# A change to a kernel

A Trainium2 kernel in raw Bass. Each change is traced through the code before it is run; then its result is given, and at the end why.

## The inputs

From the reference program:

~~~python
kernel_name = 'mk_macaron_d1_jaxref_r8_0ca6c4'
~~~

The reference program's inputs, by name, type and shape:

~~~text
L0_attn_x: float32 [8, 512, 128]
L0_attn_Wq: float32 [128, 128]
L0_attn_bq: float32 [128]
L0_attn_Wk: float32 [128, 128]
L0_attn_bk: float32 [128]
L0_attn_Wv: float32 [128, 128]
L0_attn_bv: float32 [128]
L0_attn_gamma: float32 [128]
L0_attn_beta: float32 [128]
L0_ffn_ln_gamma: float32 [128]
L0_ffn_ln_beta: float32 [128]
L0_ffn_router_w: float32 [8, 128]
L0_ffn_gate_up_w: float32 [8, 768, 128]
L0_ffn_down_w: float32 [8, 128, 384]
L0_ffn_shared_gate_up_w: float32 [256, 128]
L0_ffn_shared_down_w: float32 [128, 128]
~~~

## The kernel

This version passes the check below. Parts that the changes do not touch are left out, as marked.

~~~python
import itertools
from collections import namedtuple
from contextlib import ExitStack
import concourse.bass as bass
from concourse import mybir
F32 = mybir.dt.float32
BF16 = mybir.dt.bfloat16
I32 = mybir.dt.int32
ALU = mybir.AluOpType
ACT = mybir.ActivationFunctionType
AX_X = mybir.AxisListType.X
P = 128
D = 128
NT = 32
TB = 4
STEPS = 8
GROUPS = ((3, 3, 2), (7, 1))
LISTS = ((2, 3, 6, 8), (3, 5, 6, 7, 8))
NG = sum(len(g) for g in GROUPS)
FIRST_CHAINS = (0, 1, 2, 3, 5, 8)
LATE = (3,)
EMPTY_AT = ()
RING, XRING = STEPS, 4
NE = 8
FF = 384
FC = FF // P
XW = D + 1
RESULTS = 2 * NT * P
YB = 12
EPS = 1e-5
SCALE = 128 ** -0.5
SLOPE = 0.01
TAKEN = -3.0e38
TAKEN_BELOW = -2.9e38
RSQRT_SEED = float(0x5F3759DF)
KTOP = 32
NSTEP = 3
def sums(counts):
    return tuple(itertools.accumulate(counts, initial=0))
SPARE = NE - 1
Phase = namedtuple("Phase", "layer group steps at lo hi blocks first last")
def phases():
    group = 0
    for layer in range(2):
        for lo, end in itertools.pairwise(sums(GROUPS[layer])):
            listed, at = 0, lo
            for to in (n for n in LISTS[layer] if lo < n <= end):
# ... lines 48 to 52 left out
PHASE = tuple(phases())
PHASES = len(PHASE)
FLUSHES = sums(p.last for p in PHASE)
FIRST = sums(p.blocks for p in PHASE)
STEPS_OF = tuple(p.steps for p in PHASE if p.last)
REGION = tuple(TB * n * P + P for n in STEPS_OF)
ROWS = tuple(NE * r + SPARE * P for r in REGION)
ROW0 = sums(ROWS)
GROUP_ROWS = -(-ROW0[-1] // NG)
MOST_B = max(p.blocks for p in PHASE)
Turn = namedtuple("Turn", "a A J p mixed searched routed")
def turns():
    searched = [[None] * EMPTY_AT.count(s) + [s] for s in range(STEPS)]
    a = [None, None, *itertools.chain(*searched), None, None]
    of = [(a[n], a[n - 1], a[n - 2], None if n + 1 == len(a) or a[n + 1] in LATE else a[n + 1]) for n in range(2, len(a))]
    for n, t in enumerate(of):
        yield Turn(*t, *(sum(u[k] is not None for u in of[:n + 1]) for k in (1, 0, 2)))
TURNS = tuple(turns())
ALONE = (0,) + LATE
LAST_G = STEPS_OF[-1]
RUNS = (0, FIRST[len(LISTS[0])], FIRST[-1])
WEAVE = {
    "sp": """
        8 3 2 14 2 2 8 5 35 z1 8 50 z1 7 26 z2 58 5 10 2 4 60 4 2 z1 6 z1 2 z1 3 z6""",
    "pe": """
        z4 1 2 1 1 z1 1 2 z4 1 3 3 z1 2 4 2 9 z1 1 4 2 4 z1 1 4 3 4 z1 2 4 2 4 z1 2 106 3 z1 3 z1 17 3 z1 3 3 3 4 12 3 z1 3 6 1 7 12 4 3 8 z1 21 3 z1 3 z1 3 4
        7 z2 1 z1 3 4 z1 4 z1 3 4 11 1 z1 1 z1 1 1 z5 3 1 3 z1 1 3 4 z1 3 z1 3 4 12 1 z1 1 z1 3 4 z1 4 z1 3 2 8 z2 2 z2 2 19 4 3 6 z1 23 4 3 2 z2""",
    "act": """
        z11 1 2 1 z4 2 2 z6 1 z4 1 5 3 3 z4 6 3 z4 1 4 3 z4 1 6 3 1 11 4 66 z3 3 2 z1 3 9 z3 3 3 z5 1 2 3 9 z3 3 3 z5 3 z4 1 5 10 z3 3 3 2 z4 1 z3 17 z3 3 3
        z1 2 z1 2 5 z8 3 z1 1 z1 2 z8 6 z1 3 8 z8 2 1 1 z1 1 z8 1 z2 1 z7 2 z1 2 z1 1 2 z8 5 z1 3 9 z8 3 z1 1 z1 2 z8 6 z1 3 7 z14 2 1 10 z3 4 3 3 z4 15 2 1
        z1 3 3 3 7 5 6""",
    "dve": """
        z51 1 z3 1 z1 1 z6 1 z14 1 z7 1 z2 1 z1 1 z68 2 z9 1 z7 1 z13 1 z9 1 z4 1 z1 1 z10 1 z14 1 z13 2 z4 1 z1 1 z10 1 z10 1 z4 1 z1 1 z5 1 z2 18 z3 1 z5 1
        z4 1 z7 1 z11 1 1 z1 1 z3 1 z2 1 z3 1 z9 1 z8 1 z11 1 z4 1 z4 1 z3 1 z3 1 z3 1 z7 1 z13 1 1 1 z4 1 z4 1 z7 1 z6 1 z3 1 z9 1 z17 1 z12 1 z3 1 1 z5 1
        z12 1 z3 1 z3 1 z1 1 z6 1 z5 1 z8 1 z13 1 z28 1 z3 1 z4 1 z5 1 z7 1 z7 1 1 z89 2 z9 1 z32 1 z3 1 z4 1 z4 1 z8 1 z3 1 z4 1 z13 1 z40 1 1 1 z5 1 z6 1
        z46 1 z17 1 z2 1 z4 1 z10 1 z2 1 1 z23 1 z1 1 z19 1 1 z2 1 z14 4 z25 1 z16 2 z5 2 z2 30 z7 2 z7 2 z7 3 z7 2 z7 1 z7 1 z8""",
    "pool": """
        z20 1 1 z2 1 z1 1 z2 2 2 z2 4 z1 2 z1 2 z1 3 2 z1 1 z1 2 z1 2 1 1 2 z1 2 2 2 2 z1 4 4 4 4 4 3 5 z1 2 4 4 4 2 2 z1 28 18 6 z1 4 z1 4 z1 2 2 z1 6 8 z1 2
        2 z2 2 1 z2 1 z8 6 4 z1 2 2 2 z2 2 2 z1 6 z1 2 2 1 z5 1 z2 1 5 z1 2 4 2 z1 8 z1 2 2 4 2 z1 1 5 z3 2 6 3 5 z1 4 4""",
}
VALUES, AFTER, AFTER_LATE, PICKS, SHARED, SHARED_LATE = 9, 13, 12, 19, 26, 31
def block_parts(ahead=True):
    for e in range(NE):
        yield e, 4
    for lo, hi in itertools.pairwise(RUNS):
        down = lo
        if ahead:
            yield lo, 0
        for B in range(lo, hi):
            if not ahead:
                yield B, 0
            elif B + 1 < hi:
                yield B + 1, 0
            yield B, 1
            if B > lo and B in FIRST:
                yield B - 1, 3
                down = B
            yield B, 2
            upto = B if B + 1 in FIRST else B - 1
            while down < upto:
                yield down, 3
                down += 1
        yield hi - 1, 3
class Weave:
    def __init__(self, name, kinds, make, ahead=True):
        counts = [[0] * int(w[1:]) if w[0] == "z" else [int(w)] for w in WEAVE[name].split()]
        self.counts = itertools.chain(*counts)
        self.parts = (p for p in block_parts(ahead) if p[1] in kinds)
        self.make = make
    def __call__(self):
        for _ in range(next(self.counts)):
            self.make(*next(self.parts))
    def rest(self):
        assert next(self.counts, None) is None
        for p in self.parts:
            self.make(*p)
def macaron(nc, x, wq, bq, wk, bk, wv, bv, ga, ba, gf, bf, rw, guw, dnw, sguw, sdnw, out, xs, yt):
    ctx = ExitStack()
    with ctx:
        def sb(name, shape, dt=F32):
            return ctx.enter_context(nc.sbuf_tensor(name, shape, dt))
        def sem(name):
            return ctx.enter_context(nc.semaphore(name))
        def bank(name):
            return ctx.enter_context(nc.psum_tensor(name, [P, TB, P], F32))
        ps_g = bank("ps_g0"), bank("ps_g1")
        ps_u, ps_h = bank("ps_u"), bank("ps_h")
        ps_x, ps_y = bank("ps_x"), bank("ps_y")
        w0, w1 = bank("w0"), bank("w1")
        weight_banks = ps_g[0], ps_u, ps_h, ps_x, ps_y, ps_g[1]
        ps_lg = w1[:, 0, 0:TB * NE].rearrange("p (t e) -> p t e", e=NE)
        ps_pf = w1[:, 1, 0:(TB + 1) * NE].rearrange("p (t e) -> p t e", e=NE)
        def ff(t):
            return t[:, 0:FC, :].rearrange("p c f -> p (c f)")
        ident = sb("ident", [P, P])
        upper = sb("upper", [P, P], BF16)
        ones = sb("ones", [P, P], BF16)
        one_f = sb("one_f", [P, P])
        first_w = sb("first_w", [P, NE])
        region0 = sb("region0", [P, NG, NE])
        blk_no = sb("blk_no", [P, MOST_B])
        blk_row = sb("blk_row", [P, MOST_B])
        result_no = sb("result_no", [P, NT, 2], I32)
        pads = sb("pads", [P, NE + SPARE, XW])
        ga_b, ba_b, bv_b = (sb(n, [P, D]) for n in ("ga_b", "ba_b", "bv_b"))
        bq_c, bk_c, gf_c, bf_c = (sb(n, [P, 1]) for n in ("bq_c", "bk_c", "gf_c", "bf_c"))
        raw_gu = sb("raw_gu", [P, NE, 2 * FC, D])
        raw_dn = sb("raw_dn", [P, NE, FF])
        raw_sm = sb("raw_sm", [P, 6, P])
        raw_rw = sb("raw_rw", [NE, D])
        gu_t = sb("gu_t", [P, NE, 2 * FF])
        dn_t = sb("dn_t", [P, NE, FF])
        sm_t = sb("sm_t", [P, 6, P])
        rw_t = sb("rw_t", [P, NE])
        sg_t, su_t, sd_t, wq_t, wk_t, wv_t = (sm_t[:, n, :] for n in range(6))
        xres = sb("xres", [P, NT, D])
        lg_all = sb("lg_all", [P, NT, NE])
        oh_all = sb("oh_all", [P, 2, NT, NE])
        m1_all = sb("m1_all", [P, NT])
        gates = sb("gates", [P, 2, NT])
        run = sb("run", [P, NE])
        bn6 = sb("bn6", [P, NT, 6])
        mv = sb("mv", [P, NT, 2])
        var_e = sb("var_e", [P, NT])
        rstd = sb("rstd", [P, NT])
        nw_t = sb("nw_t", [P, NT])
        nmr = sb("nmr", [P, NT])
        zz = [sb(f"zz{n}", [P, TB, 2, XW]) for n in range(RING)]
        nz_t = sb("nz_t", [P, TB, P])
        sel = sb("sel", [P, 2 * TB + 1, NE], BF16)
        pos = sb("pos", [P, TB, NE])
        r8 = sb("r8", [P, TB, NE])
        r8b = sb("r8b", [P, TB, NE])
        r16 = sb("r16", [P, 2, TB, NE])
        f4 = sb("f4", [P, TB])
        s_idx = [sb(f"s_idx{n}", [P, 2, TB], I32) for n in range(RING)]
        sg = sb("sg", [P, TB * P])
        sh = sb("sh", [P, TB, P])
        yg = [sb(f"yg{n}", [P, TB, 2, D]) for n in range(2)]
        raw_gu_row = raw_gu[:].rearrange("p e c d -> p (e c d)")
        ends_of_yg = sums([TB * 2 * D] * LAST_G)
        yg_last = [raw_gu_row[:, lo:lo + TB * 2 * D].rearrange("p (t c d) -> p t c d", c=2, d=D) for lo in ends_of_yg[:-1]]
        blocks_at = sums([ends_of_yg[-1], 4 * FF, YB * D])[1:]
        h_t = raw_gu_row[:, blocks_at[0]:blocks_at[1]].rearrange("p (k f) -> p k f", k=4)
        yb = raw_gu_row[:, blocks_at[1]:blocks_at[2]].rearrange("p (k d) -> p k d", k=YB)
        xn = [sb(f"xn{n}", [P, TB, D]) for n in range(XRING)]
        xn_t = sb("xn_t", [P, TB, P])
        q_t = sb("q_t", [P, TB, P])
        k_t = sb("k_t", [P, TB, P])
        v = sb("v", [P, TB, D])
        sc = sb("sc", [P, TB, P])
        top = sb("top", [P, TB, KTOP])
        wk_s = sb("wk_s", [P, TB, P])
        nmax = sb("nmax", [P, TB])
        ex = sb("ex", [P, TB, P])
        pr = sb("pr", [P, TB, P])
        psum_p = sb("psum_p", [P, TB])
        rinv = sb("rinv", [P, TB])
        pr_t = sb("pr_t", [P, TB, P])
        o = sb("o", [P, TB, D])
        rr = sb("rr", [P, TB, D])
        rn = sb("rn", [P, TB, D])
        gt = sb("gt", [P, NT, NE])
        g4 = sb("g4", [P, 6, NT])
        cnt = sb("cnt", [P, NE], I32)
        full = sb("full", [P, NE], I32)
        nbk = sb("nbk", [P, NE])
        more = sb("more", [P, NE])
        skip = sb("skip", [P, NE])
        skip_of = sb("skip_of", [P, NE])
        lead = sb("lead", [P, 1])
        listed = sb("listed", [P, NE + 1])
        bend = sb("bend", [P, NE])
        upto = sb("upto", [P, NE + 1])
        cmpb = sb("cmpb", [P, MOST_B, NE])
        cmpb2 = sb("cmpb2", [P, MOST_B, NE])
        be = sb("be", [P, MOST_B])
        bs = sb("bs", [P, MOST_B])
        tab_w = sb("tab_w", [P, FIRST[-1]], I32)
        tab_r = sb("tab_r", [P, FIRST[-1]], I32)
        ends = sb("ends", [P, NG * NE], I32)
        xin = sb("xin", [P, 4, XW])
        idx = sb("idx", [P, YB], I32)
        ws = raw_dn[:].rearrange("p (k e) f -> p k (e f)", k=4)
        x_t = sb("x_t", [P, 2, P])
        sil = sb("sil", [P, 3, FF])
        ld_f, ld_c, ld_sm, ld_qkv, ld_dn = (sem(n) for n in ("ld_f", "ld_c", "ld_sm", "ld_qkv", "ld_dn"))
        ld_gu = [sem(f"ld_gu{n}") for n in range(2)]
        ld_x = [sem(f"ld_x{n}") for n in range(len(FIRST_CHAINS) - 1)]
        cst, pc, pad_z = sem("cst"), sem("pc"), sem("pad_z")
        wt_ps, wt_a, wt_v, wq_ps, wq_v = (sem(n) for n in ("wt_ps", "wt_a", "wt_v", "wq_ps", "wq_v"))
        bn1, ag1, bn2, ag2, bn3, ag3, nw, nw2, nd = (sem(n) for n in ("bn1", "ag1", "bn2", "ag2", "bn3", "ag3", "nw", "nw2", "nd"))
        z_done, ids = sem("z_done"), sem("ids")
        nzT_ps, nzT_sb, lg_ps, lg_sb = (sem(n) for n in ("nzT_ps", "nzT_sb", "lg_ps", "lg_sb"))
        shG, shU, sg_done, shh, shD, xr_done = (sem(n) for n in ("shG", "shU", "sg_done", "shh", "shD", "xr_done"))
        rc, sel_done, pf_ps = (sem(n) for n in ("rc", "sel_done", "pf_ps"))
        scat = [sem(f"scat{n}") for n in range(RING)]
        tl, tl_e, bl, ended, tab, gts, run0, padded = (
            sem(n) for n in ("tl", "tl_e", "bl", "ended", "tab", "gts", "run0", "padded"))
        cb = sem("cb")
        yld = [sem(f"yld{n}") for n in range(2)]
        yld_last = [[sem(f"yld_last{n}_{h}") for h in range(2)] for n in range(LAST_G)]
        xn_done, xnT_ps, xnT_sb, q_ps, q_sb, k_ps, k_sb, v_ps, v_sb = (
            sem(n) for n in ("xn_done", "xnT_ps", "xnT_sb", "q_ps", "q_sb", "k_ps", "k_sb", "v_ps", "v_sb"))
        s_ps, sc_sb, tk, nm_done, ex_done, pr_done, ri_done, prT_ps, prT_sb, o_ps = (
            sem(n) for n in ("s_ps", "sc_sb", "tk", "nm_done", "ex_done", "pr_done", "ri_done", "prT_ps", "prT_sb", "o_ps"))
        o_sb = sem("o_sb")
        lr_done, rr_done, rn_done, rg_done, x2_done = (sem(n) for n in ("lr_done", "rr_done", "rn_done", "rg_done", "x2_done"))
        out_st, spare = sem("out_st"), sem("spare")
        passed = {e: sem(f"passed_{n}") for e, n in (
            (nc.vector.engine, "dve"), (nc.gpsimd.engine, "pool"), (nc.sync.engine, "sp"))}
        xin_ld = [sem(f"xin_ld{k}") for k in range(4)]
        ws_ld = [sem(f"ws_ld{k}") for k in range(4)]
        yst = [sem(f"yst{k}") for k in range(YB)]
        xT_ps, xT_sb, g_ps, u_ps, sil_done, h_done, y_ps, y_sb, idx_cp = (
            sem(n) for n in ("xT_ps", "xT_sb", "g_ps", "u_ps", "sil_done", "h_done", "y_ps", "y_sb", "idx_cp"))
        CREDITS = [(xT_ps, 4), (idx_cp, 4), (xT_sb, 3), (g_ps, 5), (u_ps, 4), (sil_done, 4), (h_done, 5),
                   (y_ps, 8), (y_sb, 6), (shh, 1), (xr_done, 1), (prT_sb, 1), (pr_done, TB), (ex_done, TB),
                   (nm_done, 1), (o_ps, 1), (o_sb, 1), (v_sb, 1), (x2_done, 1), (rn_done, TB), (cb, 2 * 2 * TB)]
        ctx.enter_context(nc.allow_low_precision(reason="rows' numbers are whole and below 2**24, exact in float32"))
        block = ctx.enter_context(nc.Block())
        N_NW = 3 + 3 * NSTEP
        FIRST_NORMS = len(FIRST_CHAINS) - 1
        ROUTE_AT, AFTER_AT = TB, 2 * TB
        N_PICK = 11
        N_ROWS = 4
        N_RC = N_PICK + N_ROWS
        N_TOP = 2 * TB * (KTOP // 8)
        N_SCAT = 2 * TB * 16
        N_CB = 2 * TB
        def apart(eng):
            eng.sem_inc(passed[eng.engine], 1)
        chain_alone, chain_at, rows_before = {}, {}, {}
        c, n_x, n_z = FIRST_NORMS, 0, STEPS
        def alone(p):
            nonlocal c, n_x
            rows_before[c], chain_alone[p] = (n_x, n_z), c
            c, n_x = c + 1, n_x + 1
        for s, f in enumerate(TURNS):
            if f.a in ALONE:
                alone(f.a)
            if f.p is not None or f.J is not None:
                rows_before[c], chain_at[s] = (n_x, n_z), c
                c, n_x, n_z = c + 1, n_x + (f.p is not None), n_z + (f.J is not None)
        ps_us = (ps_u, ps_h)
        def stored_by(B, k):
            return 16 * len(range(k, B, YB))
        def last_results(eng, n, h):
            tile, k = (PHASE[-1].lo + n) * TB, h * (TB // 2)
            rows = yt[2 * P * (tile + k):2 * P * (tile + k + TB // 2)].rearrange("(t p c) d -> p t c d", p=P, c=2)
            eng.dma_start(yg_last[n][:, k:k + TB // 2], rows).then_inc(yld_last[n][h], 16)
        def last_output(eng, n, h):
            tile = (PHASE[-1].lo + n) * TB + h * (TB // 2)
            eng.wait_ge(cb, (STEPS + PHASE[-1].lo + n) * N_CB + 2 * N_CB + (h + 1) * TB)
            eng.dma_start(out[tile:tile + TB // 2].rearrange("t p d -> p t d"), xres[:, tile:tile + TB // 2, :]).then_inc(out_st, 16)
        @block.sync
        def _(sp):
            for s, n in CREDITS:
                sp.sem_inc(s, n)
            def tokens(lo, hi, s):
                sp.dma_start(xres[:, lo:hi, :], x[lo:hi].rearrange("t p d -> p t d")).then_inc(s, 16)
            chains = list(itertools.pairwise(FIRST_CHAINS))
            for n, (lo, hi) in enumerate(chains[:3]):
                tokens(lo * TB, hi * TB, ld_x[n])
            sp.wait_ge(ld_sm, 16 * 3)
            half = NE // 2
            sp.dma_start(raw_gu[:, 0:half], guw[0:half].rearrange("e (c p) d -> p e c d", p=P)).then_inc(ld_gu[0], 16)
            sp.dma_start(raw_dn[:], dnw.rearrange("e p f -> p e f")).then_inc(ld_dn, 16)
            for n, (lo, hi) in enumerate(chains[3:], 3):
                tokens(lo * TB, hi * TB, ld_x[n])
                if n == 3:
                    sp.dma_start(raw_gu[:, half:], guw[half:].rearrange("e (c p) d -> p e c d", p=P)).then_inc(ld_gu[1], 16)
            def fill_spare(g):
                at = ROW0[g] + NE * REGION[g]
                sp.dma_start(xs[at:at + SPARE * P].rearrange("(s p) d -> p s d", p=P), pads[:, NE:, :]).then_inc(spare, 16)
                turn()
            rows, offs = {}, {}
            def several(table, at, n, most):
                _, r = nc.values_load_multi_w_load_instructions(table[0:1, bass.ds(at, n)], [mybir.EngineType.SP], min_val=0, max_val=most,
                                                                skip_runtime_bounds_check_because="the tables are made on the chip from counts within these bounds")
                return r
            def bisect(B):
                return sum(B >= f for f in FIRST) - 1
            def begin(ph):
                sp.wait_ge(tab, ph + 1)
                apart(sp)
                if PHASE[ph].last:
                    sp.wait_ge(padded, FLUSHES[ph + 1] * (16 * NE))
                    apart(sp)
                    sp.wait_ge(spare, 16 * (PHASE[ph].group + 1))
                    apart(sp)
                for J in range(PHASE[ph].at, PHASE[ph].hi):
                    R = PHASE[ph].layer * STEPS + J
                    sp.wait_ge(scat[R % RING], (R // RING + 1) * N_SCAT)
                    apart(sp)
            def read(B, table, regs, most):
                many = min(4, FIRST[bisect(B) + 1] - B)
                regs.update(enumerate(several(table, B, many, most), B))
            def slot(B, part):
                k = B % 4
                ph = bisect(B)
                if part == 0:
                    if B == 0:
                        sp.wait_ge(wt_a, 1 + 2 * NE)
                        sp.wait_ge(wt_v, 1 + NE)
                    if B == FIRST[ph]:
                        begin(ph)
                        read(B, tab_r, rows, ROW0[-1] - P)
                    sp.wait_ge(idx_cp, B + 1)
                    sp.dma_start(xin[:, k, :], xs[bass.ds(rows.pop(B), P), :]).then_inc(xin_ld[k], 16)
                else:
                    if B == FIRST[ph]:
                        read(B, tab_w, offs, (NE - 1) * FF)
                    sp.wait_ge(u_ps, B + 1)
                    sp.dma_start(ws[:, k, :], gu_t[:].rearrange("p e f -> p (e f)")[:, bass.ds(offs.pop(B) * 2, 2 * FF)]).then_inc(ws_ld[k], 16)
                    if (B - FIRST[ph]) % 4 == 2 and B + 2 < FIRST[ph + 1]:
                        read(B + 2, tab_r, rows, ROW0[-1] - P)
                        read(B + 2, tab_w, offs, (NE - 1) * FF)
            turn = Weave("sp", (0, 1), slot, ahead=False)
            def fill_all(g):
                sp.wait_ge(ended, g + 1)
                apart(sp)
                for e in range(0, NE, 4):
                    at = several(ends, g * NE + e, 4, ROW0[-1] - P)
                    for n in range(4):
                        sp.dma_start(xs[bass.ds(at[n], P), :], pads[:, e + n, :]).then_inc(padded, 16)
                    turn()
            def stored(ph):
                for B in range(FIRST[ph + 1], FIRST[ph + 1] + YB):
                    sp.wait_ge(yst[B % YB], stored_by(FIRST[ph + 1], B % YB))
                    apart(sp)
            def results_of(tile):
                return yt[2 * P * tile:2 * P * (tile + TB)].rearrange("(t p c) d -> p t c d", p=P, c=2)
            def results(C, n, tile):
                sp.wait_ge(cb, C * N_CB + N_CB)
                apart(sp)
                sp.dma_start(yg[n][:], results_of(tile)).then_inc(yld[n], 16)
                turn()
            def output(C, tile):
                sp.wait_ge(cb, C * N_CB + 3 * N_CB)
                sp.dma_start(out[tile:tile + TB].rearrange("t p d -> p t d"), xres[:, tile:tile + TB, :]).then_inc(out_st, 16)
                turn()
            sp.wait_ge(pad_z, 1)
            sp.wait_ge(cst, 1)
            fill_spare(0)
            flushes = [ph for ph in range(PHASES) if PHASE[ph].last]
            for layer in range(2):
                here = [ph for ph in flushes if PHASE[ph].layer == layer]
                for ph in here:
                    if PHASE[ph].group:
                        fill_spare(PHASE[ph].group)
                    fill_all(PHASE[ph].group)
                for ph in here:
                    if ph == flushes[-1]:
                        break
                    stored(ph)
                    for J in range(PHASE[ph].lo, PHASE[ph].hi):
                        results(layer * STEPS + J, J % 2, J * TB)
                        if layer and J:
                            output(STEPS + J - 1, J * TB - TB)
            F = PHASE[-1].lo
            output(STEPS + F - 1, F * TB - TB)
            turn.rest()
            stored(PHASES - 1)
            for n in range(LAST_G):
                last_results(sp, n, 0)
            for n in range(LAST_G):
                last_output(sp, n, 0)
            sp.wait_ge(out_st, 16 * (STEPS + LAST_G))
            for k in range(YB):
                sp.wait_ge(yst[k], stored_by(FIRST[-1], k))
        @block.tensor
        def _(pe):
            pe.wait_ge(cst, 1)
# ... lines 427 to 432 left out
            def attention_weights():
                pe.wait_ge(ld_qkv, 16 * 3)
                pe.wait_ge(shh, STEPS + 1)
                prefixes_read(STEPS)
                for n in range(3):
                    t = pe.transpose(w1[:, n, :], raw_sm[:, 3 + n, :], ident[:])
                t.then_inc(wq_ps, 1)
            def prefixes_read(done):
                if done:
                    pe.wait_ge(rc, (done - 1) * N_RC + (N_PICK + 2))
            def turn_p(A, done, keyed):
                pe.wait_ge(pr_done, (A + 2) * TB)
                prefixes_read(done)
                pe.wait_ge(k_sb, keyed)
                pe.wait_ge(shh, done + 1)
                for k in range(TB):
                    t = pe.transpose(w1[:, k, :], pr[:, k, :], ident[:])
                t.then_inc(prT_ps, 1)
            def mix(A):
                pe.wait_ge(prT_sb, A + 2)
                pe.wait_ge(v_sb, A + 2)
                for k in range(TB):
                    t = pe.matmul(w1[:, k, :], pr_t[:, k, :], v[:, k, :], start=True, stop=True)
                t.then_inc(o_ps, 1)
            def turn_x(n, scored, done):
                pe.wait_ge(xn_done, (scored + 1) * TB)
                pe.wait_ge(xr_done, done + 1)
                if scored:
                    pe.wait_ge(sc_sb, scored)
                for k in range(TB):
                    t = pe.transpose(w0[:, k, :], xn[n][:, k, :], ident[:])
                t.then_inc(xnT_ps, 1)
            def turn_z(R, n, turned, valued, done):
                pe.wait_ge(z_done, (R + 1) * TB)
                prefixes_read(done)
                pe.wait_ge(o_sb, turned + 1)
                pe.wait_ge(v_sb, valued + 1)
                pe.wait_ge(shh, R + 1)
                for k in range(TB):
                    t = pe.transpose(w1[:, k, :], zz[n][:, k, 0, 0:D], ident[:])
                t.then_inc(nzT_ps, 1)
            def queries(p):
                pe.wait_ge(wq_v, 1)
                pe.wait_ge(xnT_sb, p + 1)
                pe.matmul(w0[:], wq_t, xn_t[:], start=True, stop=True).then_inc(q_ps, 1)
            def keys(p, R, done):
                pe.wait_ge(v_sb, p + 1)
                pe.wait_ge(shh, done + 1)
                if R is not None:
                    pe.wait_ge(lg_sb, R + 1)
                else:
                    prefixes_read(done)
                pe.matmul(w1[:], wk_t, xn_t[:], start=True, stop=True).then_inc(k_ps, 1)
            def logits(R):
                pe.wait_ge(nzT_sb, R + 1)
                for k in range(TB):
                    t = pe.matmul(ps_lg[:, k, :], nz_t[:, k, :], rw_t[:], start=True, stop=True)
                t.then_inc(lg_ps, 1)
            def values(a, done):
                pe.wait_ge(k_sb, a + 1)
                pe.wait_ge(o_sb, a + 1)
                prefixes_read(done)
                for k in range(TB):
                    t = pe.matmul(w1[:, k, :], xn_t[:, k, :], wv_t, start=True, stop=True)
                t.then_inc(v_ps, 1)
            def scores(a, done):
                pe.wait_ge(q_sb, a + 1)
                pe.wait_ge(k_sb, a + 1)
                pe.wait_ge(xr_done, done + 1)
                for k in range(TB):
                    t = pe.matmul(w0[:, k, :], q_t[:, k, :], k_t[:, k, :], start=True, stop=True)
                t.then_inc(s_ps, 1)
            def shared_up(R, a, p):
# ... lines 506 to 513 left out
                if a is None and p is None:
                    prefixes_read(R)
                pe.matmul(w0[:], sg_t, nz_t[:], start=True, stop=True).then_inc(shG, 1)
                pe.matmul(w1[:], su_t, nz_t[:], start=True, stop=True).then_inc(shU, 1)
            def prefixes(R, listed):
                pe.wait_ge(sel_done, R + 1)
                pe.wait_ge(shh, R + 2)
                pe.wait_ge(lg_sb, listed)
                pe.matmul(ps_pf, upper[:], sel[:, TB:, :], start=True, stop=False)
                for n in range(1, TB + 1):
                    t = pe.matmul(ps_pf, ones[:], sel[:, TB - n:2 * TB + 1 - n, :], start=False, stop=(n == TB))
                t.then_inc(pf_ps, 1)
            def shared_down(R):
                pe.wait_ge(shh, R + 2)
                for k in range(TB):
                    t = pe.matmul(w0[:, k, :], sh[:, k, :], sd_t, start=True, stop=True)
                t.then_inc(shD, 1)
            def expert(e):
# ... lines 532 to 546 left out
            def weights(B):
                return pe.value_load(tab_w[0:1, bass.ds(B, 1)], min_val=0, max_val=(NE - 1) * FF)
            def slot(B, part):
# ... lines 550 to 559 left out
                elif part == 1:
# ... lines 561 to 563 left out
                    for c in range(FC):
                        t = pe.matmul(ps_g[k][:, c, :], ws[:, k4, c * P:(c + 1) * P], x_t[:, k, :], start=True, stop=True)
                    t.then_inc(g_ps, 1)
                elif part == 2:
                    pe.wait_ge(h_done, B + 4)
                    for c in range(FC):
                        t = pe.matmul(ps_us[k][:, c, :], ws[:, k4, FF + c * P:FF + (c + 1) * P], x_t[:, k, :], start=True, stop=True)
                    t.then_inc(u_ps, 1)
                    held[B] = weights(B)
# ... lines 573 to 598 left out
            for f in TURNS:
# ... lines 600 to 602 left out
                R = None if J is None else STEPS + J
# ... lines 604 to 647 left out
        def _(act):
# ... lines 649 to 662 left out
            def expert(e):
                for n, to in ((0, gu_t[:, e, 0:FF]), (2, dn_t[:, e, :])):
                    use = 3 * e + n
                    act.wait_ge(wt_ps, 2 + use)
                    act.copy(to, ff(weight_banks[use % len(weight_banks)])).then_inc(wt_a, 1)
            def norm_x(p, chain):
                act.wait_ge(nd, chain + 1)
                if p >= XRING:
                    act.wait_ge(rr_done, p - XRING + 1)
                for k in range(TB):
                    act.activation(xn[p % XRING][:, k, :], xres[:, p * TB + k, :], ACT.Identity,
                                   bias=nmr[:, k:k + 1], scale=rstd[:, k:k + 1]).then_inc(xn_done, 1)
                    turn()
            def norm_z(R, tile, col, chain):
                act.wait_ge(nd, chain + 1)
                if R >= RING:
                    act.wait_ge(scat[R % RING], R // RING * N_SCAT)
                for k in range(TB):
                    src = xres[:, tile + k:tile + k + 1, :].broadcast_to([P, 2, D])
                    act.activation(zz[R % RING][:, k, :, 0:D], src, ACT.Identity,
                                   bias=nmr[:, col + k:col + k + 1], scale=rstd[:, col + k:col + k + 1]).then_inc(z_done, 1)
                    turn()
            def first_rows(R):
                norm_z(R, R * TB, R * TB, max(n for n in range(FIRST_NORMS) if FIRST_CHAINS[n] <= R))
            def turn_p(A):
                act.wait_ge(prT_ps, A + 1)
                act.copy(pr_t[:], w1[:]).then_inc(prT_sb, 1)
            def mix(A):
                act.wait_ge(o_ps, A + 2)
                act.wait_ge(ri_done, A + 1)
                if A:
                    act.wait_ge(rr_done, A)
                for k in range(TB):
                    t = act.activation(o[:, k, :], w1[:, k, :], ACT.Copy, scale=rinv[:, k:k + 1])
                t.then_inc(o_sb, 1)
            def turn_x(a):
                act.wait_ge(xnT_ps, a + 1)
                act.copy(xn_t[:], w0[:]).then_inc(xnT_sb, 1)
            def turn_z(R):
                act.wait_ge(nzT_ps, R + 1)
                act.activation(nz_t[:], w1[:], ACT.Identity, bias=bf_c[:], scale=gf_c[:]).then_inc(nzT_sb, 1)
            def queries(a):
                act.wait_ge(q_ps, a + 1)
                act.activation(q_t[:], w0[:], ACT.Identity, bias=bq_c[:]).then_inc(q_sb, 1)
            def keys(a):
                act.wait_ge(k_ps, a + 1)
                act.activation(k_t[:], w1[:], ACT.Identity, bias=bk_c[:]).then_inc(k_sb, 1)
            def logits(R, tile):
                act.wait_ge(lg_ps, R + 1)
                act.copy(lg_all[:, bass.ds(tile, TB), :], ps_lg).then_inc(lg_sb, 1)
            def scores(a):
                act.wait_ge(s_ps, a + 1)
                act.wait_ge(nm_done, a + 1)
                act.wait_ge(ex_done, (a + 1) * TB)
                act.copy(sc[:], w0[:]).then_inc(sc_sb, 1)
            def norm_r(A):
                act.wait_ge(nw2, A * (N_NW + 1) + (N_NW + 1))
                act.wait_ge(x2_done, A + 1)
                for k in range(TB):
                    act.activation(rn[:, k, :], rr[:, k, :], ACT.Identity,
                                   bias=nmr[:, AFTER_AT + k:AFTER_AT + k + 1], scale=rstd[:, AFTER_AT + k:AFTER_AT + k + 1]).then_inc(rn_done, 1)
                    turn()
            def shared(R):
                act.wait_ge(shG, R + 1)
                act.wait_ge(shh, R + 1)
                act.activation(sg[:], w0[:].rearrange("p t d -> p (t d)"), ACT.Silu).then_inc(sg_done, 1)
            def exps(a):
                act.wait_ge(nm_done, a + 2)
                act.wait_ge(pr_done, (a + 1) * TB)
                for k in range(TB):
                    act.activation(ex[:, k, :], sc[:, k, :], ACT.Exp, bias=nmax[:, k:k + 1], scale=SCALE).then_inc(ex_done, 1)
                    turn()
            def gates_of_layer(n):
                for k, count in ((0, 1), (1, 7)):
                    act.wait_ge(tl, n * 9 + count)
                    t, s = ((gt[:], gt[:]), (g4[:, 4, :], g4[:, 3, :]))[k]
                    act.activation(t, s, ACT.Exp).then_inc(tl_e, 1)
                    turn()
# ... lines 741 to 832 left out
        def _(dve):
            dve.memset(pads[:, :, 0:D], 0.0).then_inc(pad_z, 1)
            def expert(e):
                use = 3 * e + 1
                dve.wait_ge(wt_ps, 2 + use)
                dve.tensor_copy(gu_t[:, e, FF:2 * FF], ff(weight_banks[use % len(weight_banks)])).then_inc(wt_v, 1)
            def row(t):
                return t.rearrange("p t d -> p (t d)")
            def res(tile, k):
                return row(xres[:, bass.ds(tile + k, 1), :])
            def links(chain, at):
                n = [0]
                def link(ins, by=1):
                    n[0] += by
                    ins.then_inc(chain, by)
                    dve.wait_ge(chain, at + n[0])
                return link, n
            def stats(src, lo, bn, ag, at, turn=lambda: None):
                for k in range(TB):
                    dve.bn_stats(bn6[:, lo + k, :], src(k)).then_inc(bn, 1)
                    turn()
                for k in range(TB):
                    dve.wait_ge(bn, at + (k + 1))
                    apart(dve)
                    dve.bn_aggr(mv[:, lo + k, :], bn6[:, lo + k, :]).then_inc(ag, 1)
            def stats_before(a, tile):
                dve.wait_ge(cb, a * N_CB + 3 * N_CB)
                apart(dve)
                stats(lambda k: res(tile, k), 0, bn1, ag1, a * TB, turn)
            def stats_after(A):
                dve.wait_ge(rr_done, A + 1)
                apart(dve)
                stats(lambda k: rr[:, k, :], AFTER_AT, bn2, ag2, A * TB, turn)
            def stats_route(R, A, tile):
                dve.wait_ge(x2_done, A + 2)
                apart(dve)
                stats(lambda k: res(tile, k), ROUTE_AT, bn3, ag3, R * TB, turn)
            N_NORM = 2 + 3 * NSTEP
            def newton(n, chain, at, lo, mid, hi):
# ... lines 872 to 883 left out
                if n == 1:
                    u = dve.tensor_scalar(y.bitcast(I32), w.bitcast(I32), -0.5, RSQRT_SEED, ALU.mult, ALU.add)
                elif n % 3 == 2:
                    u = dve.scalar_tensor_tensor(t, y, -0.5, y, ALU.mult, ALU.mult)
# ... lines 888 to 894 left out
            def centre(lo, hi, done):
                dve.scalar_tensor_tensor(nmr[:, lo:hi], mv[:, lo:hi, 0], -1.0, rstd[:, lo:hi], ALU.mult, ALU.mult).then_inc(done, 1)
            def norms_after(n, A):
                if n == 0:
                    dve.wait_ge(ag2, A * TB + TB)
                if n < N_NORM:
                    newton(n, nw2, A * (N_NW + 1), AFTER_AT, AFTER_AT + TB, AFTER_AT + TB)
                else:
                    centre(AFTER_AT, AFTER_AT + TB, nw2)
            def first_stats(R):
                if R in FIRST_CHAINS:
                    dve.wait_ge(ld_x[FIRST_CHAINS.index(R)], 16)
                stats(lambda k: res(R * TB, k), R * TB, bn3, ag3, R * TB, turn)
            def first_norms(J, lo, hi):
                dve.wait_ge(ag3, hi)
                for m in range(N_NORM):
                    newton(m, nw, J * N_NW, lo, lo, hi)
                    turn()
                centre(lo, hi, nd)
                turn()
            def bc(t):
                return t.rearrange("p (t o) -> p t o", o=1).broadcast_to([P, TB, NE])
            def tokens(t):
                return t.rearrange("p (o e) -> p o e", o=1).broadcast_to([P, TB, NE])
# ... lines 919 to 951 left out
            def shared(R):
                dve.wait_ge(shU, R + 1)
                dve.wait_ge(sg_done, R + 1)
                dve.tensor_tensor(sh[:].rearrange("p t d -> p (t d)"), sg[:], w1[:].rearrange("p t d -> p (t d)"),
                                  ALU.mult).then_inc(shh, 1)
                turn()
# ... lines 958 to 972 left out
            def shared_joins(R, tile):
                dve.wait_ge(shD, R + 1)
                xr = xres[:, bass.ds(tile, TB), :]
                dve.scalar_tensor_tensor(xr, w0[:], 0.5, xr, ALU.mult, ALU.add).then_inc(xr_done, 1)
                turn()
            def gates_of_layer(l):
                chained, n = links(tl, l * 9)
                def link(ins):
                    chained(ins)
                    turn()
# ... lines 983 to 997 left out
            def region(g):
                return row(region0[:, bass.ds(g, 1), :])
            def region_ends(g):
                dve.tensor_copy(ends[:, bass.ds(g * NE, NE)], run[:]).then_inc(ended, 1)
# ... lines 1002 to 1006 left out
                def link(ins):
                    chained(ins)
                    turn()
                bn = blk_no[:, 0:nb].rearrange("p (b o) -> p b o", o=1).broadcast_to([P, nb, NE])
                def every(t):
                    return t.rearrange("p (o e) -> p o e", o=1).broadcast_to([P, nb, NE])
# ... lines 1013 to 1051 left out
            def start_group(g):
                dve.tensor_copy(run[:], region(g)).then_inc(run0, 1)
                dve.wait_ge(run0, g + 1)
            def combine(C, n, tile):
                dve.wait_ge(yld[n], (C - n) * 8 + 16)
                join(C, yg[n], tile)
            def join(C, y, tile):
                for c in range(2):
                    for k in range(TB):
                        if c:
                            dve.wait_ge(cb, C * N_CB + (2 * N_CB + k + 1))
                        joined(y, tile, c, k)
                        turn()
            def joined(y, tile, c, k):
                dve.scalar_tensor_tensor(res(tile, k), y[:, k, c, :], gates[:, c, bass.ds(tile + k, 1)],
                                         res(tile, k), ALU.mult, ALU.add).then_inc(cb, 1)
            def last_joins(n, h):
                J = PHASE[-1].lo + n
                dve.wait_ge(yld_last[n][h], 16)
                for c in range(2):
                    for k in range(h * (TB // 2), (h + 1) * (TB // 2)):
                        if c:
                            dve.wait_ge(cb, (STEPS + J) * N_CB + 2 * N_CB + h * (TB // 2) + k + 1)
                        joined(yg_last[n], J * TB, c, k)
            def leaky(A, n):
                dve.wait_ge(o_sb, A + 2)
                dve.scalar_tensor_tensor(o[:], o[:], SLOPE, o[:], ALU.mult, ALU.max).then_inc(lr_done, 1)
                dve.wait_ge(lr_done, A + 1)
                dve.wait_ge(rn_done, A * TB + TB)
                dve.tensor_tensor(rr[:], o[:], xn[n][:], ALU.add).then_inc(rr_done, 1)
                turn()
            def values(a):
                dve.wait_ge(v_ps, a + 1)
                dve.wait_ge(o_ps, a + 1)
                dve.tensor_tensor(v[:], w1[:], bv_b[:].rearrange("p (o d) -> p o d", o=1).broadcast_to([P, TB, D]),
                                  ALU.add).then_inc(v_sb, 1)
            def search(a, between):
                n = 0
                dve.wait_ge(sc_sb, a + 1)
                apart(dve)
                for r in range(KTOP // 8):
                    at = a * N_TOP + 2 * TB * r
                    src = wk_s if r else sc
                    eight = slice(8 * r, 8 * r + 8)
                    for k in range(TB):
                        if r:
                            dve.wait_ge(tk, at + (k + 1 - TB))
                            apart(dve)
                        dve.max(top[:, k, eight], src[:, k, :]).then_inc(tk, 1)
                        between(n)
                        n += 1
                    for k in range(TB):
                        dve.wait_ge(tk, at + (k + 1))
                        apart(dve)
                        dve.match_replace(wk_s[:, k, :], top[:, k, eight], src[:, k, :], TAKEN).then_inc(tk, 1)
                        between(n)
                        n += 1
                    if r == 0:
                        dve.tensor_scalar(nmax[:], top[:, :, 0], -SCALE, None, ALU.mult).then_inc(nm_done, 1)
            def probabilities(a):
                for k in range(TB):
                    dve.wait_ge(tk, a * N_TOP + (N_TOP - TB + k + 1))
                    dve.wait_ge(ex_done, a * TB + (TB + k + 1))
                    dve.scalar_tensor_tensor(pr[:, k, :], wk_s[:, k, :], TAKEN_BELOW, ex[:, k, :], ALU.is_lt, ALU.mult,
                                             accum_out=psum_p[:, k:k + 1]).then_inc(pr_done, 1)
                    turn()
                dve.wait_ge(pr_done, a * TB + 2 * TB)
                dve.reciprocal(rinv[:], psum_p[:]).then_inc(ri_done, 1)
                dve.wait_ge(ri_done, a + 1)
            def slot(B, part):
                if part == 4:
                    expert(B)
                    return
                k4, k = B % 4, B % 2
                dve.wait_ge(u_ps, B + 5)
                dve.wait_ge(sil_done, B + 5)
                dve.wait_ge(y_ps, B + 5)
                dve.tensor_tensor(h_t[:, k4, :], sil[:, B % 3, :], ff(ps_us[k]), ALU.mult).then_inc(h_done, 1)
            turn = Weave("dve", (2, 4), slot)
            def route(R):
                tile = R * TB
                for m in range(N_PICK + 1):
                    pick(m, R, tile)
                shared(R)
                for m in range(N_ROWS):
                    rows(m, R, s_idx[R % RING], tile)
                after_step(0, R)
                shared_joins(R, tile)
            def first_chain(n):
                lo, hi = FIRST_CHAINS[n], FIRST_CHAINS[n + 1]
                for J in range(lo, hi):
                    first_stats(J)
                first_norms(n, lo * TB, hi * TB)
            first_chain(0)
            dve.wait_ge(wt_ps, 1)
            dve.tensor_copy(rw_t[:], ps_lg[:, 0, :]).then_inc(wt_v, 1)
            turn()
            dve.wait_ge(cst, 1)
            start_group(0)
            for R in range(STEPS):
                if R + 1 in FIRST_CHAINS[:-1]:
                    first_chain(FIRST_CHAINS.index(R + 1))
                route(R)
            dve.wait_ge(ld_c, 16 * 5)
            dve.wait_ge(wq_ps, 1)
            dve.tensor_copy(sm_t[:, 3:6, :], w1[:, 0:3, :]).then_inc(wq_v, 1)
            turn()
            gates_of_layer(0)
            dve.wait_ge(gts, 1)
            def norms(n, J, p, R):
                if n == 0:
                    for b, ag in ((p, ag1), (R, ag3)):
                        if b is not None:
                            dve.wait_ge(ag, b * TB + TB)
                lo, hi = 0 if p is not None else ROUTE_AT, ROUTE_AT + TB if R is not None else ROUTE_AT
                if n == N_NORM:
                    centre(lo, hi, nd)
                    return
                if n == 1:
                    if p is not None:
                        dve.wait_ge(xn_done, rows_before[J][0] * TB)
                    dve.wait_ge(z_done, rows_before[J][1] * TB)
                newton(n, nw, J * N_NW, lo, ROUTE_AT, hi)
            def before(p):
                combine(p, p % 2, p * TB)
                stats_before(p, p * TB)
            def rows_now(p):
                for m in range(N_NORM + 1):
                    norms(m, chain_alone[p], p, None)
                    turn()
            for s, f in enumerate(TURNS):
                a, A, Jr, p = f[:4]
                if a in ALONE:
                    before(a)
                    rows_now(a)
                if p is not None:
                    before(p)
                R, rt = (None, None) if Jr is None else (STEPS + Jr, Jr * TB)
                after = AFTER if a is not None else AFTER_LATE
                if R is not None:
                    stats_route(R, Jr, rt)
                def between(m):
                    if m <= N_NORM and s in chain_at:
                        norms(m, chain_at[s], p, R)
                    if m == VALUES and a is not None:
                        values(a)
                    if m == after and A is not None:
                        leaky(A, A % XRING)
                    if m == after + 1 and A is not None:
                        stats_after(A)
                    if after + 2 <= m <= after + 2 + N_NORM and A is not None:
                        norms_after(m - (after + 2), A)
                    if PICKS <= m <= PICKS + N_PICK and R is not None:
                        pick(m - PICKS, R, rt)
                    if m == (SHARED if a is not None else SHARED_LATE) and R is not None:
                        shared(R)
                    turn()
                if a is not None:
                    search(a, between)
                    probabilities(a)
                else:
                    for m in range(N_TOP):
                        between(m)
                if R is not None:
                    for m in range(N_ROWS):
                        rows(m, R, s_idx[R % RING], rt)
                    shared_joins(R, rt)
                if Jr is not None:
                    after_step(1, Jr)
            gates_of_layer(1)
            dve.wait_ge(gts, 2)
            for J in range(PHASE[-1].lo):
                combine(STEPS + J, J % 2, J * TB)
            turn.rest()
            for n in range(LAST_G):
                for h in range(2):
                    last_joins(n, h)
        @block.gpsimd
        def _(pool):
            pool.memset(upto[:], 0.0)
            pool.memset(listed[:], 0.0)
            pool.memset(sel[:], 0.0).then_inc(pc, 1)
            pool.memset(one_f[:], 1.0).then_inc(pc, 1)
            pool.memset(ones[:], 1.0).then_inc(pc, 1)
            pool.wait_ge(pc, 3)
            pool.affine_select(out=ident[:], in_=one_f[:], compare_op=ALU.is_equal, fill=0.0, base=0,
                               pattern=[[-1, P]], channel_multiplier=1)
            pool.affine_select(out=upper[:], in_=ones[:], compare_op=ALU.is_ge, fill=0.0, base=-1,
                               pattern=[[1, P]], channel_multiplier=-1)
            def count(t, pattern, base=0, rows=0):
                return pool.iota(t, pattern=pattern, base=base, channel_multiplier=rows, allow_small_or_imprecise_dtypes=True)
            count(first_w[:], [[-1, NE]], NE)
            for g in range(NG):
                count(region0[:, g, :], [[REGION[g], NE]], ROW0[g])
            count(blk_row[:], [[P, MOST_B]])
            count(blk_no[:], [[1, MOST_B]])
            count(result_no[:], [[2 * P, NT], [1, 2]], 0, 2)
            count(pads[:, :, D].bitcast(I32), [[P, NE + SPARE]], RESULTS, 1).then_inc(pc, 1)
            pool.wait_ge(pc, 4)
            pool.nop().then_inc(cst, 1)
            def wide(t):
                return t[:].rearrange("p (o d) -> p o d", o=1).broadcast_to([P, TB, D])
            def number(R, n, tile):
                pool.wait_ge(rc, R * N_RC + N_RC)
                apart(pool)
                pool.tensor_copy(zz[n][:, :, :, D].bitcast(I32), result_no[:, tile:tile + TB, :]).then_inc(ids, 1)
                pool.wait_ge(ids, R + 1)
                apart(pool)
            def scatter(n, turn=lambda: None):
                for k in range(TB):
                    for c in range(2):
                        pool.indirect_dma_start(xs, bass.IndirectOffsetOnAxis(s_idx[n][:, c, k:k + 1], 0),
                                                zz[n][:, k, c, :], None).then_inc(scat[n], 16)
                        turn()
            def attended(A, tile):
                pool.wait_ge(rn_done, A * TB + 2 * TB)
                pool.tensor_tensor(rn[:], rn[:], wide(ga_b), ALU.mult).then_inc(rg_done, 1)
                pool.wait_ge(rg_done, A * 2 + 1)
                pool.tensor_tensor(rn[:], rn[:], wide(ba_b), ALU.add).then_inc(rg_done, 1)
                pool.wait_ge(rg_done, A * 2 + 2)
                xr = xres[:, bass.ds(tile, TB), :]
                pool.tensor_tensor(xr, xr, rn[:], ALU.add).then_inc(x2_done, 1)
                turn()
            def slot(B, part):
                k4, ky = B % 4, B % YB
                if part == 0:
                    pool.wait_ge(xT_ps, B + 5)
                    if B >= YB:
                        pool.wait_ge(yst[ky], stored_by(B, ky))
                    apart(pool)
                    pool.tensor_copy(idx[:, ky:ky + 1], xin[:, k4, D:D + 1].bitcast(I32)).then_inc(idx_cp, 1)
                else:
                    pool.wait_ge(y_sb, B + 7)
                    pool.wait_ge(idx_cp, B + 5)
                    apart(pool)
                    pool.indirect_dma_start(yt, bass.IndirectOffsetOnAxis(idx[:, ky:ky + 1], 0),
                                            yb[:, ky, :], None).then_inc(yst[ky], 16)
            turn = Weave("pool", (0, 3), slot)
            for R in range(STEPS):
                number(R, R % RING, R * TB)
                turn()
                scatter(R % RING, turn)
            pool.wait_ge(ld_c, 16 * 5)
            for a, A, J, *_ in TURNS:
                if A is not None:
                    attended(A, A * TB)
                if J is not None:
                    number(STEPS + J, J % RING, J * TB)
                    turn()
                    scatter(J % RING, turn)
            turn.rest()
def kernel(L0_attn_x, L0_attn_Wq, L0_attn_bq, L0_attn_Wk, L0_attn_bk, L0_attn_Wv, L0_attn_bv, L0_attn_gamma,
           L0_attn_beta, L0_ffn_ln_gamma, L0_ffn_ln_beta, L0_ffn_router_w, L0_ffn_gate_up_w, L0_ffn_down_w,
           L0_ffn_shared_gate_up_w, L0_ffn_shared_down_w):
    import numpy as np
    import concourse.bacc as bacc
    from concourse.bass_utils import run_bass_kernel_spmd
    nc = bacc.Bacc("TRN2", target_bir_lowering=False, num_devices=1)
    given = dict(x=np.ascontiguousarray(L0_attn_x).reshape(NT, P, D), wq=L0_attn_Wq, bq=L0_attn_bq, wk=L0_attn_Wk,
                 bk=L0_attn_bk, wv=L0_attn_Wv, bv=L0_attn_bv, ga=L0_attn_gamma, ba=L0_attn_beta, gf=L0_ffn_ln_gamma,
                 bf=L0_ffn_ln_beta, rw=L0_ffn_router_w, guw=L0_ffn_gate_up_w, dnw=L0_ffn_down_w,
                 sguw=L0_ffn_shared_gate_up_w, sdnw=L0_ffn_shared_down_w)
    arrays = {f"in_{n}": np.ascontiguousarray(a) for n, a in given.items()}
    args = [nc.dram_tensor(n, a.shape, mybir.dt.from_np(a.dtype), kind="ExternalInput").ap() for n, a in arrays.items()]
    out = nc.dram_tensor("out", (NT, P, D), F32, kind="ExternalOutput").ap()
    xs = nc.dram_tensor("rows", (NG * GROUP_ROWS, XW), F32).ap()
    yt = nc.dram_tensor("results", (RESULTS + (NE + SPARE) * P, D), F32).ap()
    macaron(nc, *args, out, xs, yt)
    r = run_bass_kernel_spmd(nc, [arrays], core_ids=[0])
    return r.results[0]["out"].reshape(L0_attn_x.shape)
~~~

## The check

Each version is built for the chip and then run in the instruction-level simulator with its race detector on. The run must end, and the outputs must be finite and agree with the reference within bounds. A version can fail by a data race, a semaphore race, a deadlock, NaN or inf, wrong values, a read of memory that it has not written, or a refusal by the build. The simulator fills memory that was never written with NaN and refuses most reads of bytes that still belong to an earlier tile.

## Change 1, to the kernel above

~~~diff
--- before.py
+++ after.py
@@ -236,6 +236,7 @@
         ws = raw_dn[:].rearrange("p (k e) f -> p k (e f)", k=4)
         x_t = sb("x_t", [P, 2, P])
         sil = sb("sil", [P, 3, FF])
+        still = sb("still", [P, 350], I32)
         ld_f, ld_c, ld_sm, ld_qkv, ld_dn = (sem(n) for n in ("ld_f", "ld_c", "ld_sm", "ld_qkv", "ld_dn"))
         ld_gu = [sem(f"ld_gu{n}") for n in range(2)]
         ld_x = [sem(f"ld_x{n}") for n in range(len(FIRST_CHAINS) - 1)]
@@ -1251,6 +1252,8 @@
             pool.nop().then_inc(cst, 1)
             def wide(t):
                 return t[:].rearrange("p (o d) -> p o d", o=1).broadcast_to([P, TB, D])
+            def apart_in_time():
+                pool.iota(still[:], pattern=[[1, 350]], base=0, channel_multiplier=0)
             def number(R, n, tile):
                 pool.wait_ge(rc, R * N_RC + N_RC)
                 apart(pool)
@@ -1262,6 +1265,8 @@
                     for c in range(2):
                         pool.indirect_dma_start(xs, bass.IndirectOffsetOnAxis(s_idx[n][:, c, k:k + 1], 0),
                                                 zz[n][:, k, c, :], None).then_inc(scat[n], 16)
+                        if in_turns:
+                            apart_in_time()
                         turn()
             def attended(A, tile):
                 pool.wait_ge(rn_done, A * TB + 2 * TB)
@@ -1286,12 +1291,16 @@
                     apart(pool)
                     pool.indirect_dma_start(yt, bass.IndirectOffsetOnAxis(idx[:, ky:ky + 1], 0),
                                             yb[:, ky, :], None).then_inc(yst[ky], 16)
+                    if in_turns:
+                        apart_in_time()
             turn = Weave("pool", (0, 3), slot)
+            in_turns = False
             for R in range(STEPS):
                 number(R, R % RING, R * TB)
                 turn()
                 scatter(R % RING, turn)
             pool.wait_ge(ld_c, 16 * 5)
+            in_turns = True
             for a, A, J, *_ in TURNS:
                 if A is not None:
                     attended(A, A * TB)
~~~

### Trace

1. The diff, hunk by hunk.
   - Hunk 1 adds `still`, an SBUF tensor `[P, 350]` I32, which is 1400 bytes per partition.
   - Hunk 2 adds `apart_in_time()`, a Pool `iota` that writes all of `still`, with no wait and no increment.
   - Hunk 3 calls it after each scatter DMA when `in_turns` holds.
   - Hunk 4 calls it after each result DMA in `slot`, sets `in_turns = False` before the first loop, and sets it `True` before the loop over `TURNS`.

2. Space. The large terms, in bytes per partition, are:
   - `raw_gu` 24576, `gu_t` 24576, `raw_dn` 12288, `dn_t` 12288, `xres` 16384;
   - eight `zz` of 4128, making 33024;
   - `pads` 15*129*4 = 7740, `yg` 8192, `xn` 8192, `sil` 4608;
   - eighteen [P, 512] fp32 working tiles or their equal, near 34000;
   - `raw_sm` and `sm_t` 6144.

   With the small tables, everything not sized by `MOST_B` or `FIRST[-1]` comes to about 204850. Those two depend on `phases`, which is partly left out. About 31 blocks for a three-step flush (24 plus 7) and some 163 blocks in all would add about 3800, giving roughly 208600. Adding 1400 gives about 210000. The Trainium skill's SBUF page gives 224 KiB active, less 16 KiB of descriptor scratch, so about 208 KiB. The estimate fits by nearly 3 KB, less any rounding of small tensors. The exact total cannot be formed, but no printed line takes it past the limit.

3. Is the operand legal? `still[:]` is SBUF, int32, 128 partitions, start 4-byte aligned. The pattern `[[1, 350]]` gives 350 elements, the tile's width. The values run from 0 to 349. `result_no` is already an int32 `iota` target. The missing `allow_small_or_imprecise_dtypes` matters for narrow or inexact types, and int32 holds these values exactly. GpSimd touches no PSUM here.

4. Does Python find `in_turns` when needed? `scatter` and `slot` read it as a closure variable of the Pool block. `Weave("pool", (0, 3), slot)` only stores `slot`, so the assignment after that line precedes the first call. In the first loop it is `False`, so R = 0..7 emits no iota, including result slots run by `turn()`. From `TURNS` on, each of the 8 routed steps emits 4*2 = 8 iotas between scatters, and every part-3 slot emits one, `turn.rest()` included.

5. Can the new instruction upset a count? `scat[n]` still gets 8*16 = 128 per use, which is `N_SCAT`. `yst[ky]` still gets 16 per block, and `idx_cp` one per block. The `Weave` lists count calls of `turn`, and the number of those calls is unchanged. The iota waits for nothing, so it adds no edge that could close a cycle. It only makes the queue later: Pool's `number`, `attended` and slot waits come after a finite delay.

6. Does the delay release a buffer early? The neighbours are DMAs reading `s_idx`, `zz`, `idx` and `yb`. Their readers complete through `scat` and `yst`, and the rewriters wait on those: `norm_z` has `act.wait_ge(scat[R % RING], ...)`, and part 0 has `pool.wait_ge(yst[ky], stored_by(B, ky))`. These hold whatever the speed. Later issue moves the completions with it.

7. Is `still` racing with itself? The last scatter iota of a step and the next result iota, or two scatter iotas with one DMA between them, write the same 1400 bytes with no semaphore. No instruction reads `still`, so no stale read exists. All writers sit on one engine. The skill's GPSIMD page says each core serves its own 16 partitions of every instruction and begins the next after finishing its share, so for any byte the same core writes both times in order. Its stale-read warning concerns a read across cores, which is absent here. The values are also identical. Existing Pool lines rely on the same property: the un-incremented `count(first_w[:], ...)` is covered only by the `pc` increment of a later `iota`. A detector that demands a semaphore between any two writes on one engine would object; this remains the riskiest point.

8. Port sharing with VectorE only blocks one party for a time, by the SBUF page, and adds no ordering hazard. The iota reads nothing, so it reads no unwritten memory and no NaN reaches an output.

9. Weighing: counts, waits and values are unchanged, and space appears sufficient. The riskiest access is the repeated unsynchronised write of `still`, closed by one engine, one core per partition and no reader. The forecast is a pass with slower Pool issue, a data race on `still` being the main alternative.

Verdict before the run: it passes the check (chance of passing: 66 in 100).

### Result

The version failed with a data race.

~~~text
RaceCondition: Single-core race (core 0)
WRITE(still) without proper synchronization with prior op WRITE(still) which is Pool instruction #211, but this WRITE is only synchronized with Pool instructions through #208.
Prior Instruction I-18393 :  PL Iota out=[dt.int32@still_set:[[350, 128], [1, 350]]] pattern=[[1, 350]] base=0 channel_multiplier=0 
Current Instruction I-18404 :  PL Iota out=[dt.int32@still_set:[[350, 128], [1, 350]]] pattern=[[1, 350]] base=0 channel_multiplier=0 
~~~

## Trying a fix

Step 7 named this access but dismissed it: the prior write of `still`, Pool instruction #211 (I-18393), lies outside what I-18404 is synchronized with, through #208. Each iota must wait for the previous one's completion. `apart_in_time` serves every call; `pc`, settled at 4, can carry the count.

~~~diff
--- before.py
+++ after.py
@@ -1253,6 +1253,8 @@
             def wide(t):
                 return t[:].rearrange("p (o d) -> p o d", o=1).broadcast_to([P, TB, D])
+            stills = itertools.count(4)
             def apart_in_time():
-                pool.iota(still[:], pattern=[[1, 350]], base=0, channel_multiplier=0)
+                pool.wait_ge(pc, next(stills))
+                pool.iota(still[:], pattern=[[1, 350]], base=0, channel_multiplier=0).then_inc(pc, 1)
             def number(R, n, tile):
                 pool.wait_ge(rc, R * N_RC + N_RC)
~~~

The first iota waits for `pc` at 4, already reached; each later one waits for every earlier iota's increment, so no two writes of `still` are unordered. All new increments follow Pool's wait for 4, so earlier waits on `pc` stay safe. Each awaited increment comes from an earlier Pool instruction, so no cycle arises, and no space or semaphore is added. The remaining risk is a fault elsewhere that the race report hid. Chance of passing: 90 in 100.

The patched version passed the check.

The pass confirms that a completed predecessor, counted on `pc`, is the order that the check wanted; the patched version was not run on a chip. The patch cures the fault with real order. It gives up queueing an iota behind an unfinished one: Pool's queue holds there, and so do the DMAs behind it. That no left-out line raises `pc`, as "settled at 4" needs, is taken as likely.

## Why change 1 failed

The message supplies the deciding rule: queue order on Pool does not count as synchronization between two writes of the same bytes. Before the change there was no `still` to write.

On a chip no harm is expected: nothing reads `still`, both writes hold identical values, and both start at partition 0, so by the GPSIMD page one core serves each partition and starts an instruction after its share of the previous one.

The trace in hindsight. Step 7 found the right access, and its warning held: "A detector that demands a semaphore between any two writes on one engine would object; this remains the riskiest point." It nevertheless took one engine, one core per partition and no reader as enough for the check. Its support, that existing lines such as `count(first_w[:], ...)` rely on the same property, is false: those iotas write different tensors, or different slices of `region0`, so none overwrites another. The printed code offered a better guide. `attended` rewrites `rn[:]` twice on Pool, reading it each time, and puts `pool.wait_ge(rg_done, A * 2 + 1)` between. Step 9 carried the false closure into the forecast.

Step 2's total is an estimate with a guessed `MOST_B`, and its "eighteen" tiles do not agree with "near 34000", since 18 tiles of 2048 bytes are 36864. The patched version keeps `still` at its full size and passes, so space was not the limit. Step 5 was right that the iota "adds no edge that could close a cycle", but the missing edge to its predecessor was the fault.

To carry over. When Pool compute instructions write the same bytes more than once, as a repeated delay instruction does, check that a wait or an explicit drain orders each write after the previous one, even though both are in Pool's queue and even if nobody reads the bytes.
